# A change to a kernel

A Trainium2 kernel in raw Bass. Each change is traced through the code before it is run; then its result is given, and at the end why.

## The inputs

The reference program's inputs, by name, type and shape:

~~~text
x: float32 [8, 256, 128]
cond_256: float32 [8, 32]
L0_cond_rms_w: float32 [128]
L0_cond_wg_W: float32 [128, 8]
L0_cond_wg_b: float32 [8]
L0_cond_gg_W: float32 [32, 8]
L0_cond_gg_b: float32 [8]
L0_cond_W1: float32 [8, 128, 256]
L0_cond_b1: float32 [8, 256]
L0_cond_W2: float32 [8, 256, 256]
L0_cond_b2: float32 [8, 256]
L0_cond_W3: float32 [8, 256, 128]
L0_cond_b3: float32 [8, 128]
L1_cond_q_right: float32 [4, 32]
L1_cond_spectral_gate: float32 [1, 1, 1, 32]
~~~

## The kernel

This version passes the check below.

~~~python
from contextlib import ExitStack
import concourse.bass as bass
from concourse import mybir
F32 = mybir.dt.float32
F16 = mybir.dt.float16
I32 = mybir.dt.int32
ALU = mybir.AluOpType
ACT = mybir.ActivationFunctionType
X_AXIS = mybir.AxisListType.X
P = 128
BATCH, SEQ, H = 8, 256, 128
TOKENS = BATCH * SEQ
COLS = TOKENS // P
E, M, G = 8, 256, 32
TOP_K = 2
PAIRS = TOP_K * COLS
MC = M // P
UNROLL = 6
NOW = 3
NUM_TILES = (TOP_K * TOKENS + E * (P - 1)) // P
TABLE = NUM_TILES + 1
QUAT = 4
QD = H // QUAT
CHUNKS = 4
CPC = COLS // CHUNKS
LAST_PARTS = [(0, 4), (4, 8), (8, 12), (12, 14), (14, 16)]
ACT_SQUARES = 1
X_BANKS = [0, 1, 6, 7]
ROT_BANKS = [6, 7, 0, 1]
MASK = -3.0e38
HOT_PARTS = 8
DVE_PARTS = 5
PART = PAIRS // HOT_PARTS
GATHERS_AHEAD = 7
EPS_RMS = 1e-6
EPS_QUAT = 1e-8
LEFT_PIECES = [(0, 4, 4, 0, True, 1), (1, 1, 3, 1, True, -1), (5, 5, 3, 0, False, 1),
               (7, 2, 2, 2, True, 1), (14, 1, 1, 1, True, 1), (11, 2, 2, 1, True, -1), (6, 1, 1, 3, True, -1)]
RIGHT_PIECES = [(0, 4, 4, 0, True, 1), (1, 1, 3, 1, True, -1), (5, 5, 3, 0, False, 1),
                (7, 2, 2, 2, True, -1), (14, 1, 1, 1, True, -1), (11, 2, 2, 1, True, 1), (6, 1, 1, 3, True, 1)]
B1_AT = 0
W1_AT = B1_AT + MC
B2_AT = W1_AT + M
W2_AT = B2_AT + MC
EARLY_COLS = W2_AT + MC * M
W3_AT, B3_AT = 0, MC * H
LATE_COLS = B3_AT + H
EXPERT_COLS = EARLY_COLS + LATE_COLS
FIRST_STEADY = UNROLL - 2
LAST_STEP = NUM_TILES
STEADY_TRIPS = (NUM_TILES - 2 - FIRST_STEADY) // UNROLL
PEEL_AFTER = FIRST_STEADY + STEADY_TRIPS * UNROLL
ROWS = -(-NUM_TILES // UNROLL)
LOOP_WARM_UPS = 20
WARM_UPS = 16
def live(t):
    return not isinstance(t, int) or 0 <= t < NUM_TILES
def transposes_last(i):
    return isinstance(i, int) and i < 2
def wait_count(engine, semaphore, count):
    if isinstance(count, int) and count <= 0:
        return
    engine.wait_ge(semaphore, count)
def moe_rotation(nc, x, cond, rms_w, wg_w, wg_b, gg_w, gg_b, w1, b1, w2, b2, w3, b3,
                 q_right, gate, out):
    y_rows = nc.dram_tensor("y_rows", (TOP_K * TOKENS + TABLE * P, H), F32, kind="Internal").ap()
    with ExitStack() as ctx:
        def sb(name, shape, dt=F32):
            return ctx.enter_context(nc.sbuf_tensor(name, shape, dt))
        def ps(name, shape):
            return ctx.enter_context(nc.psum_tensor(name, shape, F32))
        def sem(name):
            return ctx.enter_context(nc.semaphore(name))
        x_sb = sb("x_sb", [P, COLS, H])
        w3_sb = sb("w3_sb", [P, E * MC, H])
        b12_sb = sb("b12_sb", [2 * E * MC, P])
        b3_sb = sb("b3_sb", [E, H])
        rms_sb = sb("rms_sb", [H, 1])
        wg_sb = sb("wg_sb", [H, E])
        gate_b_sb = sb("gate_b_sb", [1, 2, E])
        gg_sb = sb("gg_sb", [G, E])
        cond_t = sb("cond_t", [G, BATCH])
        qr_t = sb("qr_t", [QD, QUAT])
        gate_t = sb("gate_t", [QD, 1])
        ident = sb("ident", [P, P])
        before = sb("before", [P, P], F16)
        ones16 = sb("ones16", [P, P], F16)
        ones_row = sb("ones_row", [1, P])
        lane_i = sb("lane_i", [P, P], I32)
        lane16 = sb("lane16", [P, P], F16)
        rev_e_i = sb("rev_e_i", [P, E], I32)
        rev_e = sb("rev_e", [P, E])
        minus16 = sb("minus16", [P, P], F16)
        token1_i = sb("token1_i", [P, COLS], I32)
        token1 = sb("token1", [P, COLS])
        spare_i = sb("spare_i", [P, TABLE], I32)
        spare = sb("spare", [P, TABLE])
        tiles_i = sb("tiles_i", [1, ROWS * UNROLL], I32)
        tiles_f = sb("tiles_f", [1, ROWS * UNROLL])
        zeros_e = sb("zeros_e", [P, E])
        x_sq = sb("x_sq", [P, COLS, H])
        x_t = sb("x_t", [H, COLS, P])
        wg_rms = sb("wg_rms", [H, E])
        cond_rep = sb("cond_rep", [G, BATCH, COLS])
        var = sb("var", [P, COLS])
        rms = sb("rms", [P, COLS])
        rstd = sb("rstd", [P, COLS])
        logits = sb("logits", [P, COLS, E])
        best = sb("best", [P, TOP_K, COLS])
        rest = sb("rest", [P, COLS, E])
        scaled_bias = sb("scaled_bias", [P, COLS, E])
        off_best = sb("off_best", [P, COLS, E])
        best_off = sb("best_off", [P, TOP_K, COLS])
        shifted = sb("shifted", [P, COLS, E])
        shifted_best = sb("shifted_best", [P, TOP_K, COLS])
        exp_best = sb("exp_best", [P, TOP_K, COLS])
        expv = sb("expv", [P, COLS, E])
        row_sum = sb("row_sum", [P, COLS])
        weight = sb("weight", [P, TOP_K, COLS])
        key = sb("key", [P, COLS, E])
        key_max = sb("key_max", [P, COLS])
        chosen = sb("chosen", [P, TOP_K, COLS, E])
        picks = sb("picks", [P, E, COLS], F16)
        picks_before = sb("picks_before", [P, E * COLS + 1], F16)
        zeros16 = sb("zeros16", [P, E * COLS], F16)
        count_up = sb("count_up", [P, E], I32)
        tile_count = sb("tile_count", [P, E], I32)
        tile_bound = sb("tile_bound", [P, E + 1])
        position = sb("position", [P, E, COLS])
        pos_chosen = sb("pos_chosen", [P, TOP_K, COLS, E])
        slot_i = sb("slot_i", [P, PAIRS], I32)
        lane_of_i = sb("lane_of_i", [P, PAIRS], I32)
        tile_of_i = sb("tile_of_i", [P, PAIRS], I32)
        neg_lane = sb("neg_lane", [P, PAIRS])
        lane_off = sb("lane_off", [P, PAIRS - DVE_PARTS * PART, P], F16)
        lane_hot = sb("lane_hot", [P, PAIRS, P], F16)
        tile_is = sb("tile_is", [P, PAIRS, TABLE], F16)
        tile_hot = sb("tile_hot", [P, PAIRS, TABLE], F16)
        second = sb("second", [P, TABLE])
        filled = sb("filled", [P, TABLE])
        is_second = sb("is_second", [P, TABLE])
        is_unused = sb("is_unused", [P, TABLE])
        row_1 = sb("row_1", [P, TABLE])
        gather_f = sb("gather_f", [P, TABLE])
        gather_row = sb("gather_row", [P, TABLE], I32)
        scatter_row = sb("scatter_row", [P, TABLE], I32)
        ended = sb("ended", [1, ROWS * UNROLL, E])
        expert_f = sb("expert_f", [1, ROWS * UNROLL])
        tile_col = sb("tile_col", [1, ROWS * UNROLL], I32)
        warm = sb("warm", [P, 1])
        q_sq = sb("q_sq", [QD, BATCH + QUAT])
        q_norm = sb("q_norm", [QD, 2])
        q_root = sb("q_root", [QD, 2])
        q_inv = sb("q_inv", [QD, 2])
        gate_inv = sb("gate_inv", [QD, 1])
        left = sb("left", [QD, QUAT * QUAT])
        right_t = sb("right_t", [QD, QUAT * QUAT])
        lr_prod = sb("lr_prod", [QD, QUAT, QUAT, QUAT])
        lr_sum = sb("lr_sum", [QD, QUAT, QUAT])
        coef = sb("coef", [QD, QUAT, QUAT])
        rot0 = sb("rot0", [H, H])
        rot = sb("rot", [H, H])
        w3_t = sb("w3_t", [H, E * MC, P])
        b3_t = sb("b3_t", [H, E])
        b3_cols = sb("b3_cols", [H, E, P])
        experts = sb("experts", [P, E, EXPERT_COLS])
        early_now = sb("early_now", [P, NOW, EARLY_COLS])
        late_now = sb("late_now", [P, UNROLL, LATE_COLS])
        x_g = sb("x_g", [P, UNROLL, H])
        x_gt = sb("x_gt", [H, P])
        h1_t = sb("h1_t", [P, 2, MC, P])
        h2_t = sb("h2_t", [P, MC, P])
        y = sb("y", [P, UNROLL, H])
        y_back = sb("y_back", [P, TOP_K, COLS, H])
        weight_diag = sb("weight_diag", [P, COLS, P])
        out_sb = sb("out_sb", [P, COLS, H])
        bank = [ps(f"bank{n}", [P, 512]) for n in range(8)]
        s_x = [sem(f"x_loaded{g}") for g in range(CHUNKS)]
        s_router_in, s_quat_in = sem("router_weights_loaded"), sem("quaternions_loaded")
        s_bias_in, s_b3_in = sem("gate_biases_loaded"), sem("b3_loaded")
        s_w12, s_w3, s_b12 = sem("w1_w2_loaded"), sem("w3_loaded"), sem("b1_b2_loaded")
        s_b12tp, s_b12t = sem("b1_b2_transposed"), sem("b1_b2_placed")
        s_const = sem("constants_made")
        s_pool = sem("pool_steps")
        s_signed = sem("quaternion_signs_placed")
        s_sq = sem("x_squared")
        s_tr = sem("x_transposed")
        s_xt = sem("x_t_copied")
        s_wgr = sem("wg_rms_made")
        s_bias = sem("gate_bias_done")
        s_logit = sem("logits_done")
        s_var, s_rms, s_qn, s_qroot = sem("var_made"), sem("rms_made"), sem("q_norm_made"), sem("q_root_made")
        s_shift, s_exp, s_weight = sem("logits_shifted"), sem("exp_made"), sem("weights_made")
        s_pick = sem("picks_made")
        s_rank, s_count = sem("ranks_done"), sem("picks_counted")
        s_dve = sem("router_steps")
        s_slot, s_lane_hot, s_tile_is, s_tile_hot = (sem("slots_made"), sem("lanes_one_hot"), sem("tiles_compared"),
                                                     sem("tiles_one_hot"))
        s_neg_lane, s_lane_off, s_act_hot = sem("lanes_negated"), sem("lanes_subtracted"), sem("last_lanes_one_hot")
        s_inv = sem("slots_inverted")
        s_tables, s_row = sem("tables_made"), sem("tile_rows_made")
        s_rot = sem("rotation_made")
        s_w3tp, s_w3t = sem("w3_transposed"), sem("w3_t_copied")
        s_w3rp, s_w3r = sem("w3_rotated"), sem("w3_rot_copied")
        s_b3tp, s_b3t, s_b3rp, s_b3r = sem("b3_transposed"), sem("b3_spread"), sem("b3_rotated"), sem("b3_rows_copied")
        s_gather = [sem(f"gathered{n}") for n in range(UNROLL)]
        s_early, s_late = sem("early_weights_fetched"), sem("late_weights_fetched")
        s_t0, s_xgt = sem("tile_transposed"), sem("tile_t_copied")
        s_l1, s_h1t = sem("layer1_done"), sem("h1_ready")
        s_l2, s_h2t = sem("layer2_half_done"), sem("h2_half_ready")
        s_l3, s_y = sem("layer3_done"), sem("y_ready")
        s_scatter = [sem(f"scattered{n}") for n in range(UNROLL)]
        s_back = [[sem(f"y{k}_loaded{g}") for g in range(len(LAST_PARTS))] for k in range(TOP_K)]
        s_diag, s_first, s_out, s_store = (sem("weight_diagonals_made"), sem("first_choice_added"), sem("out_made"),
                                           sem("stored"))
        block = ctx.enter_context(nc.Block())
        x_rows = x.rearrange("b s h -> (b s) h")
        x_pc = x_rows.rearrange("(p c) h -> p c h", c=COLS)
        out_pc = out.rearrange("b s h -> (b s) h").rearrange("(p c) h -> p c h", c=COLS)
        def chunk(g):
            return slice(g * CPC, (g + 1) * CPC)
        def out_psum(g, c):
            at = (c - LAST_PARTS[g][0]) * H
            return bank[(7 + g) % 8][:, at:at + H]
        @block.sync
        def _(sp):
            def load_x(g):
                sp.dma_start(x_sb[:, chunk(g), :], x_pc[:, chunk(g), :]).then_inc(s_x[g], 16)
            for g in range(CHUNKS):
                load_x(g)
            sp.dma_start(cond_t[:, :], cond.rearrange("b g -> g b"),
                         allow_slow_non_contiguous=True).then_inc(s_quat_in, 16)
            sp.dma_start(qr_t[:, :], q_right.rearrange("q d -> d q"),
                         allow_slow_non_contiguous=True).then_inc(s_quat_in, 16)
            sp.dma_start(gate_t[:, :], gate.rearrange("a b c d -> d (a b c)")).then_inc(s_quat_in, 16)
            sp.dma_start(gg_sb[:, :], gg_w).then_inc(s_bias_in, 16)
            sp.dma_start(gate_b_sb[:, 0, :], wg_b.rearrange("(a e) -> a e", a=1)).then_inc(s_bias_in, 16)
            sp.dma_start(gate_b_sb[:, 1, :], gg_b.rearrange("(a e) -> a e", a=1)).then_inc(s_bias_in, 16)
            sp.dma_start(b3_sb[:, :], b3).then_inc(s_b3_in, 16)
            for layer, b in enumerate((b1, b2)):
                sp.dma_start(b12_sb[layer * E * MC:(layer + 1) * E * MC, :],
                             b.rearrange("e (c p) -> (e c) p", p=P)).then_inc(s_b12, 16)
            sp.dma_start(w3_sb[:, :, :], w3.rearrange("e (c p) h -> p (e c) h", p=P)).then_inc(s_w3, 16)
            sp.dma_start(experts[:, :, W1_AT:W1_AT + M], w1.rearrange("e h m -> h e m")).then_inc(s_w12, 16)
            for c in range(MC):
                at = W2_AT + c * M
                sp.dma_start(experts[:, :, at:at + M],
                             w2[:, c * P:(c + 1) * P, :].rearrange("e p m -> p e m")).then_inc(s_w12, 16)
            for n in range(UNROLL):
                sp.wait_ge(s_scatter[n], 16 * len(range(n, NUM_TILES, UNROLL)))
            y_pc = y_rows[0:TOP_K * TOKENS, :].rearrange("(k p c) h -> p k c h", k=TOP_K, c=COLS)
            for g, (a, b) in enumerate(LAST_PARTS):
                for k in range(TOP_K):
                    sp.dma_start(y_back[:, k, a:b, :], y_pc[:, k, a:b, :]).then_inc(s_back[k][g], 16)
            for g, (a, b) in enumerate(LAST_PARTS):
                sp.wait_ge(s_out, g + 1)
                sp.dma_start(out_pc[:, a:b, :], out_sb[:, a:b, :]).then_inc(s_store, 16)
            sp.wait_ge(s_store, 16 * len(LAST_PARTS))
        @block.gpsimd
        def _(pool):
            pool.memset(ident[:, :], 0.0).then_inc(s_pool, 1)
            pool.wait_ge(s_pool, 1)
            pool.affine_select(out=ident[:, :], in_=ident[:, :], compare_op=ALU.not_equal, fill=1.0,
                               base=0, pattern=[[-1, P]], channel_multiplier=1).then_inc(s_const, 1)
            pool.wait_ge(s_quat_in, 16 * 3)
            pool.tensor_copy(cond_rep[:, :, :], cond_t[:, :].unsqueeze(2).to_broadcast([G, BATCH, COLS]))
            pool.memset(ones_row[:, :], 1.0).then_inc(s_const, 1)
            for table, q, pieces in ((left, cond_t, LEFT_PIECES), (right_t, qr_t, RIGHT_PIECES)):
                for first, stride, count, component, moves, sign in pieces:
                    source = q[:, component:component + count] if moves else \
                        q[:, component:component + 1].to_broadcast([QD, count])
                    last = pool.tensor_scalar(table[:, first:first + stride * (count - 1) + 1:stride], source,
                                              float(sign), None, ALU.mult)
            last.then_inc(s_signed, 1)
            pool.iota(rev_e_i[:, :], pattern=[[-1, E]], base=E, channel_multiplier=0)
            pool.memset(before[:, :], 1.0).then_inc(s_pool, 1)
            pool.wait_ge(s_pool, 2)
            pool.tensor_copy(rev_e[:, :], rev_e_i[:, :]).then_inc(s_const, 1)
            pool.affine_select(out=before[:, :], in_=before[:, :], compare_op=ALU.is_ge, fill=0.0,
                               base=-1, pattern=[[1, P]], channel_multiplier=-1)
            pool.memset(ones16[:, :], 1.0)
            pool.memset(minus16[:, :], -1.0)
            pool.memset(zeros16[:, :], 0.0)
            pool.memset(zeros_e[:, :], 0.0)
            pool.memset(picks_before[:, 0:1], 0.0)
            pool.memset(tile_bound[:, 0:1], 0.0)
            pool.iota(lane_i[:, :], pattern=[[1, P]], base=0, channel_multiplier=0)
            pool.iota(token1_i[:, :], pattern=[[1, COLS]], base=1, channel_multiplier=COLS)
            pool.iota(tiles_i[:, :], pattern=[[1, ROWS * UNROLL]], base=0, channel_multiplier=0)
            pool.iota(spare_i[:, :], pattern=[[P, TABLE]], base=TOP_K * TOKENS + 1,
                      channel_multiplier=1).then_inc(s_pool, 1)
            pool.wait_ge(s_pool, 3)
            pool.tensor_copy(lane16[:, :], lane_i[:, :])
            pool.tensor_copy(token1[:, :], token1_i[:, :])
            pool.tensor_copy(tiles_f[:, :], tiles_i[:, :])
            pool.tensor_copy(spare[:, :], spare_i[:, :]).then_inc(s_const, 1)
            for k in range(TOP_K):
                pairs = slice(k * COLS, (k + 1) * COLS)
                pool.wait_ge(s_tile_is, k + 1)
                pool.tensor_tensor(tile_hot[:, pairs, :], tile_is[:, pairs, :],
                                   token1[:, :].unsqueeze(2).to_broadcast([P, COLS, TABLE]),
                                   ALU.mult).then_inc(s_tile_hot, 1)
            def gather(t):
                wait_count(pool, s_t0, t - UNROLL + 1)
                pool.indirect_dma_start(
                    out=x_g[:, t % UNROLL, :], out_offset=None, in_=x_rows,
                    in_offset=bass.IndirectOffsetOnAxis(ap=gather_row[:, t:t + 1], axis=0),
                ).then_inc(s_gather[t % UNROLL], 16)
            def scatter(t):
                pool.wait_ge(s_y, t + 1)
                pool.indirect_dma_start(
                    out=y_rows, out_offset=bass.IndirectOffsetOnAxis(ap=scatter_row[:, t:t + 1], axis=0),
                    in_=y[:, t % UNROLL, :], in_offset=None,
                ).then_inc(s_scatter[t % UNROLL], 16)
            pool.wait_ge(s_tables, 1)
            for t in range(NUM_TILES + GATHERS_AHEAD):
                if t < NUM_TILES:
                    gather(t)
                if t == 0:
                    pool.wait_ge(s_tables, 3)
                if t >= GATHERS_AHEAD:
                    scatter(t - GATHERS_AHEAD)
        @block.scalar
        def _(act):
            act.dma_start(wg_sb[:, :], wg_w).then_inc(s_router_in, 16)
            act.dma_start(rms_sb[:, :], rms_w.rearrange("(h a) -> h a", a=1)).then_inc(s_router_in, 16)
            act.wait_ge(s_const, 1)
            act.activation(warm[:, :], ident[:, 0:1], ACT.Sqrt)
            for g in range(CHUNKS):
                if g < ACT_SQUARES:
                    act.wait_ge(s_x[g], 16)
                    act.activation(x_sq[:, chunk(g), :], x_sb[:, chunk(g), :], ACT.Square).then_inc(s_sq, 1)
                act.wait_ge(s_tr, g + 1)
                act.activation(x_t[:, chunk(g), :], bank[X_BANKS[g]][:, :], ACT.Copy).then_inc(s_xt, 1)
            act.wait_ge(s_var, 1)
            act.activation(rms[:, :], var[:, :], ACT.Sqrt).then_inc(s_rms, 1)
            act.wait_ge(s_qn, 1)
            act.activation(q_root[:, :], q_norm[:, :], ACT.Sqrt).then_inc(s_qroot, 1)
            act.wait_ge(s_b12tp, 1)
            for layer, at in enumerate((B1_AT, B2_AT)):
                act.activation(experts[:, :, at:at + MC],
                               bank[0][:, layer * E * MC:(layer + 1) * E * MC].rearrange("p (e c) -> p e c", c=MC),
                               ACT.Copy).then_inc(s_b12t, 1)
            act.wait_ge(s_b3tp, 1)
            act.activation(b3_t[:, :], bank[1][:, 0:E], ACT.Copy).then_inc(s_b3t, 1)
            act.wait_ge(s_b3t, 1)
            act.activation(b3_cols[:, :, :], b3_t[:, :].unsqueeze(2).to_broadcast([H, E, P]),
                           ACT.Copy).then_inc(s_b3t, 1)
            for g in range(CHUNKS):
                act.wait_ge(s_w3tp, g + 1)
                act.activation(w3_t[:, chunk(g), :], bank[6 + g % 2][:, :], ACT.Copy).then_inc(s_w3t, 1)
            act.wait_ge(s_shift, 2)
            act.activation(expv[:, :, :], shifted[:, :, :], ACT.Exp)
            act.activation(exp_best[:, :, :], shifted_best[:, :, :], ACT.Exp).then_inc(s_exp, 1)
            for g in range(CHUNKS):
                act.wait_ge(s_w3rp, g + 1)
                at = EARLY_COLS + W3_AT
                act.activation(experts[:, g * E // CHUNKS:(g + 1) * E // CHUNKS, at:at + MC * H],
                               bank[ROT_BANKS[g]][:, :].rearrange("p (e n) -> p e n", n=MC * H),
                               ACT.Copy).then_inc(s_w3r, 1)
            act.wait_ge(s_neg_lane, 1)
            for n in range(DVE_PARTS, HOT_PARTS):
                for k in range(n * PART, (n + 1) * PART):
                    last = act.activation(lane_off[:, k - DVE_PARTS * PART, :], lane16[:, :], ACT.Abs,
                                          bias=neg_lane[:, k:k + 1])
                last.then_inc(s_lane_off, 1)
                act.wait_ge(s_lane_off, n - DVE_PARTS + 1)
                act.activation(lane_hot[:, n * PART:(n + 1) * PART, :],
                               lane_off[:, (n - DVE_PARTS) * PART:(n - DVE_PARTS + 1) * PART, :],
                               ACT.Relu, scale=-1.0, bias=1.0).then_inc(s_act_hot, 1)
            for g in range(2):
                act.wait_ge(s_b3rp, g + 1)
                at = EARLY_COLS + B3_AT
                act.activation(experts[:, 4 * g:4 * g + 4, at:at + H],
                               bank[ROT_BANKS[g]][:, :].rearrange("p (e h) -> p e h", h=H), ACT.Copy).then_inc(s_b3r, 1)
            def relu1(t, u):
                act.wait_ge(s_l1, t + 1)
                for c in range(MC):
                    last = act.activation(h1_t[:, u % 2, c, :], bank[1 + u % 2][:, c * P:(c + 1) * P], ACT.Relu,
                                          bias=early_now[:, u % NOW, B1_AT + c:B1_AT + c + 1])
                last.then_inc(s_h1t, 1)
            def copy_tile_t(t, u):
                act.wait_ge(s_t0, t + 1)
                act.activation(x_gt[:, :], bank[0][:, 0:P], ACT.Copy).then_inc(s_xgt, 1)
            def relu2(t, u):
                for c in range(MC):
                    act.wait_ge(s_l2, t * MC + (c + 1))
                    act.activation(h2_t[:, c, :], bank[3 + c][:, 0:P], ACT.Relu,
                                   bias=early_now[:, u % NOW, B2_AT + c:B2_AT + c + 1]).then_inc(s_h2t, 1)
            def step(i, u):
                if live(i + 1):
                    relu1(i + 1, u + 1)
                if live(i + 2) and not transposes_last(i):
                    copy_tile_t(i + 2, u + 2)
                if live(i):
                    relu2(i, u)
                if live(i + 2) and transposes_last(i):
                    copy_tile_t(i + 2, u + 2)
            for i in range(-2, FIRST_STEADY):
                step(i, i)
            with act.Fori(0, STEADY_TRIPS) as n:
                for u in range(FIRST_STEADY, FIRST_STEADY + UNROLL):
                    step(n * UNROLL + u, u)
            for i in range(PEEL_AFTER, LAST_STEP + 1):
                step(i, i)
        @block.vector
        def _(dve):
            steps = [0]
            def step(instruction, filler=None):
                steps[0] += 1
                instruction.then_inc(s_dve, 1)
                if filler is not None:
                    filler()
                dve.wait_ge(s_dve, steps[0])
            def over_e(ap):
                return ap.unsqueeze(2).to_broadcast([P, COLS, E])
            dve.wait_ge(s_router_in, 16 * 2)
            dve.tensor_scalar(wg_rms[:, :], wg_sb[:, :], rms_sb[:, :], None, ALU.mult).then_inc(s_wgr, 1)
            for g in range(CHUNKS):
                if g >= ACT_SQUARES:
                    dve.wait_ge(s_x[g], 16)
                    dve.tensor_tensor(x_sq[:, chunk(g), :], x_sb[:, chunk(g), :], x_sb[:, chunk(g), :],
                                      ALU.mult).then_inc(s_sq, 1)
                dve.wait_ge(s_sq, g + 1)
                last = dve.tensor_reduce(var[:, chunk(g)], x_sq[:, chunk(g), :], X_AXIS, ALU.add)
            step(last)
            dve.tensor_scalar(var[:, :], var[:, :], 1.0 / H, EPS_RMS, ALU.mult, ALU.add).then_inc(s_var, 1)
            dve.wait_ge(s_quat_in, 16 * 3)
            dve.tensor_tensor(q_sq[:, 0:BATCH], cond_t[:, :], cond_t[:, :], ALU.mult)
            step(dve.tensor_tensor(q_sq[:, BATCH:], qr_t[:, :], qr_t[:, :], ALU.mult))
            dve.tensor_reduce(q_norm[:, 0:1], q_sq[:, 0:BATCH], X_AXIS, ALU.add)
            step(dve.tensor_reduce(q_norm[:, 1:2], q_sq[:, BATCH:], X_AXIS, ALU.add))
            dve.tensor_scalar(q_norm[:, :], q_norm[:, :], EPS_QUAT, None, ALU.add).then_inc(s_qn, 1)
            dve.wait_ge(s_rms, 1)
            dve.wait_ge(s_bias, 1)
            step(dve.tensor_tensor(scaled_bias[:, :, :], bank[3][:, 0:E].unsqueeze(1).to_broadcast([P, COLS, E]),
                                   over_e(rms[:, :]), ALU.mult))
            dve.wait_ge(s_logit, 1)
            step(dve.tensor_tensor(logits[:, :, :], bank[2][:, 0:P].rearrange("p (c e) -> p c e", e=E),
                                   scaled_bias[:, :, :], ALU.add))
            dve.wait_ge(s_const, 3)
            rev = rev_e[:, :].unsqueeze(1).to_broadcast([P, COLS, E])
            def pick(k, source, fillers):
                step(dve.tensor_reduce(best[:, k, :], source[:, :, :], X_AXIS, ALU.max), fillers[0])
                step(dve.tensor_tensor(key[:, :, :], source[:, :, :], over_e(best[:, k, :]), ALU.is_equal), fillers[1])
                step(dve.tensor_tensor(key[:, :, :], key[:, :, :], rev, ALU.mult), fillers[2])
                step(dve.tensor_reduce(key_max[:, :], key[:, :, :], X_AXIS, ALU.max), fillers[3])
                step(dve.tensor_tensor(chosen[:, k, :, :], rev, over_e(key_max[:, :]), ALU.is_equal), fillers[4])
            def spread(j):
                return dve.tensor_tensor(rot0[QD * j:QD * (j + 1), :].rearrange("p (i d) -> p i d", i=QUAT),
                                         ident[0:QD, 0:QD].unsqueeze(1).to_broadcast([QD, QUAT, QD]),
                                         coef[:, j, :].unsqueeze(2).to_broadcast([QD, QUAT, QD]), ALU.mult)
            def quaternion_product():
                dve.wait_ge(s_signed, 1)
                dve.tensor_tensor(
                    lr_prod[:, :, :, :],
                    left[:, :].rearrange("d (i k) -> d i k", k=QUAT).unsqueeze(1).to_broadcast([QD, QUAT, QUAT, QUAT]),
                    right_t[:, :].rearrange("d (j k) -> d j k", k=QUAT).unsqueeze(2).to_broadcast([QD, QUAT, QUAT, QUAT]),
                    ALU.mult)
            def invert_norms():
                dve.wait_ge(s_qroot, 1)
                dve.reciprocal(q_inv[:, :], q_root[:, :])
            pick(0, logits, [
                lambda: dve.reciprocal(rstd[:, :], rms[:, :]),
                lambda: dve.tensor_tensor(off_best[:, :, :], logits[:, :, :], over_e(best[:, 0, :]), ALU.subtract),
                lambda: (invert_norms(), quaternion_product()),
                lambda: dve.tensor_tensor(shifted[:, :, :], off_best[:, :, :], over_e(rstd[:, :]),
                                          ALU.mult).then_inc(s_shift, 1),
                lambda: (dve.tensor_reduce(lr_sum[:, :, :], lr_prod[:, :, :, :], X_AXIS, ALU.add),
                         dve.tensor_tensor(gate_inv[:, :], q_inv[:, 1:2], gate_t[:, :], ALU.mult))])
            step(dve.scalar_tensor_tensor(out=rest[:, :, :], in0=chosen[:, 0, :, :], scalar=MASK,
                                          in1=logits[:, :, :], op0=ALU.mult, op1=ALU.add))
            pick(1, rest, [
                lambda: dve.tensor_scalar(coef[:, :, :], lr_sum[:, :, :], q_inv[:, 0:1], gate_inv[:, :],
                                          ALU.mult, ALU.mult),
                lambda: dve.tensor_tensor(best_off[:, :, :], best[:, :, :],
                                          best[:, 0, :].unsqueeze(1).to_broadcast([P, TOP_K, COLS]), ALU.subtract),
                lambda: (spread(0), spread(1)),
                lambda: dve.tensor_tensor(shifted_best[:, :, :], best_off[:, :, :],
                                          rstd[:, :].unsqueeze(1).to_broadcast([P, TOP_K, COLS]),
                                          ALU.mult).then_inc(s_shift, 1),
                lambda: (spread(2), spread(3))])
            step(dve.tensor_tensor(picks[:, :, :].rearrange("p e c -> p c e"), chosen[:, 0, :, :],
                                   chosen[:, 1, :, :], ALU.add))
            dve.wait_ge(s_const, 4)
            dve.tensor_tensor_scan(picks_before[:, 1:], picks[:, :, :].rearrange("p e c -> p (e c)"),
                                   zeros16[:, :], 0.0, ALU.add, ALU.add).then_inc(s_pick, 1)
            dve.tensor_tensor(rot[:, :], rot0[:, :], ident[:, :], ALU.add).then_inc(s_rot, 1)
            dve.wait_ge(s_count, 1)
            step(dve.tensor_scalar(count_up[:, :], bank[4][:, 0:E], float(P - 1), None, ALU.add))
            step(dve.tensor_scalar(tile_count[:, :], count_up[:, :], P.bit_length() - 1, None, ALU.arith_shift_right))
            step(dve.tensor_tensor_scan(tile_bound[:, 1:], tile_count[:, :], zeros_e[:, :], 0.0, ALU.add, ALU.add))
            dve.wait_ge(s_rank, 1)
            step(dve.scalar_tensor_tensor(
                out=position[:, :, :], in0=tile_bound[:, 0:E].unsqueeze(2).to_broadcast([P, E, COLS]),
                scalar=float(P), in1=bank[5][:, 0:P].rearrange("p (e c) -> p e c", e=E),
                op0=ALU.mult, op1=ALU.add))
            step(dve.tensor_tensor(
                pos_chosen[:, :, :, :], chosen[:, :, :, :],
                position[:, :, :].rearrange("p e c -> p c e").unsqueeze(1).to_broadcast([P, TOP_K, COLS, E]), ALU.mult))
            step(dve.tensor_reduce(slot_i[:, :], pos_chosen[:, :, :, :].rearrange("p k c e -> p (k c) e"),
                                   X_AXIS, ALU.max))
            dve.tensor_scalar(tile_of_i[:, :], slot_i[:, :], 7, None, ALU.arith_shift_right).then_inc(s_slot, 1)
            dve.tensor_scalar(lane_of_i[:, :], slot_i[:, :], P - 1, None, ALU.bitwise_and).then_inc(s_slot, 1)
            dve.wait_ge(s_slot, 2)
            dve.tensor_scalar(neg_lane[:, :], lane_of_i[:, :], -1.0, None, ALU.mult).then_inc(s_neg_lane, 1)
            for k in range(TOP_K):
                pairs = slice(k * COLS, (k + 1) * COLS)
                dve.tensor_tensor(tile_is[:, pairs, :],
                                  lane16[:, 0:TABLE].unsqueeze(1).to_broadcast([P, COLS, TABLE]),
                                  tile_of_i[:, pairs].unsqueeze(2).to_broadcast([P, COLS, TABLE]),
                                  ALU.is_equal).then_inc(s_tile_is, 1)
            for n in range(DVE_PARTS):
                pairs = slice(n * PART, (n + 1) * PART)
                shape = [P, PART, P]
                dve.tensor_tensor(lane_hot[:, pairs, :], lane16[:, :].unsqueeze(1).to_broadcast(shape),
                                  lane_of_i[:, pairs].unsqueeze(2).to_broadcast(shape),
                                  ALU.is_equal).then_inc(s_lane_hot, 1)
            dve.wait_ge(s_inv, 1)
            step(dve.tensor_copy(second[:, :], bank[3][:, 0:TABLE]))
            step(dve.tensor_tensor(filled[:, :], bank[2][:, 0:TABLE], second[:, :], ALU.add))
            dve.tensor_scalar(gather_row[:, :], filled[:, :], -1.0, 0.0, ALU.add, ALU.max).then_inc(s_tables, 1)
            dve.tensor_scalar(is_second[:, :], second[:, :], 0.0, float(TOKENS), ALU.is_gt, ALU.mult)
            step(dve.scalar_tensor_tensor(out=is_unused[:, :], in0=filled[:, :], scalar=0.0, in1=spare[:, :],
                                          op0=ALU.is_equal, op1=ALU.mult))
            dve.tensor_tensor(row_1[:, :], filled[:, :], is_second[:, :], ALU.add).then_inc(s_tables, 1)
            dve.wait_ge(s_tables, 2)
            dve.scalar_tensor_tensor(out=scatter_row[:, :], in0=row_1[:, :], scalar=-1.0, in1=is_unused[:, :],
                                     op0=ALU.add, op1=ALU.add).then_inc(s_tables, 1)
            step(dve.tensor_tensor(ended[:, :, :], tiles_f[:, :].unsqueeze(2).to_broadcast([1, ROWS * UNROLL, E]),
                              tile_bound[0:1, 1:].unsqueeze(1).to_broadcast([1, ROWS * UNROLL, E]), ALU.is_ge))
            step(dve.tensor_reduce(expert_f[:, :], ended[:, :, :], X_AXIS, ALU.add))
            dve.tensor_scalar(tile_col[:, :], expert_f[:, :], float(E - 1), float(EXPERT_COLS),
                              ALU.min, ALU.mult).then_inc(s_row, 1)
            def fetch_early(t, u, expert_col):
                wait_count(dve, s_h2t, (t - (NOW - 1)) * MC)
                dve.tensor_copy(early_now[:, u % NOW, :],
                                experts_flat[:, bass.ds(expert_col, EARLY_COLS)]).then_inc(s_early, 1)
            def bias3(t, u, lap):
                dve.wait_ge(s_l3, t + 1)
                wait_count(dve, s_late, t + 1)
                wait_count(dve, s_scatter[u % UNROLL], 16 * lap)
                dve.tensor_tensor(y[:, u % UNROLL, :], bank[5 + u % 2][:, 0:H], late_now[:, u % UNROLL, B3_AT:B3_AT + H],
                                  ALU.add).then_inc(s_y, 1)
            def fetch_late(t, u, expert_col):
                if u == 0:
                    dve.wait_ge(s_w3r, CHUNKS)
                    dve.wait_ge(s_b3r, 2)
                wait_count(dve, s_y, t - (UNROLL - 1))
                dve.tensor_copy(late_now[:, u % UNROLL, :],
                                experts_flat[:, bass.ds(expert_col + EARLY_COLS, LATE_COLS)]).then_inc(s_late, 1)
            def step_tiles(i, u, lap, expert_col):
                if live(i + 2):
                    fetch_early(i + 2, u + 2, expert_col)
                if live(i - 1):
                    bias3(i - 1, u - 1, lap)
                if live(i + 2):
                    fetch_late(i + 2, u + 2, expert_col)
            dve.wait_ge(s_row, 1)
            dve.wait_ge(s_w12, 16 * 3)
            dve.wait_ge(s_b12t, 2)
            experts_flat = experts[:, :, :].rearrange("p e n -> p (e n)")
            now, ahead = [[dve.alloc_register(f"{name}{k}") for k in range(UNROLL)] for name in ("now", "ahead")]
            def column(register):
                return dve.snap(register, min_val=0, max_val=(E - 1) * EXPERT_COLS)
            dve.reg_load(now, tile_col[0:1, 0:UNROLL])
            dve.reg_load(ahead, tile_col[0:1, UNROLL:2 * UNROLL])
            for i in range(-2, FIRST_STEADY):
                step_tiles(i, i, (i - 1) // UNROLL, column(now[i + 2]))
            dve.wait_ge(s_exp, 1)
            step(dve.tensor_reduce(row_sum[:, :], expv[:, :, :], X_AXIS, ALU.add))
            step(dve.reciprocal(row_sum[:, :], row_sum[:, :]))
            dve.tensor_tensor(weight[:, :, :], exp_best[:, :, :],
                              row_sum[:, :].unsqueeze(1).to_broadcast([P, TOP_K, COLS]),
                              ALU.mult).then_inc(s_weight, 1)
            for k in range(UNROLL):
                dve.reg_mov(now[k], ahead[k])
            with dve.Fori(0, STEADY_TRIPS) as n:
                for k in range(UNROLL):
                    step_tiles(n * UNROLL + (FIRST_STEADY + k), FIRST_STEADY + k, n + (FIRST_STEADY + k - 1) // UNROLL,
                               column(now[k]))
                    if k == 1:
                        dve.reg_load(ahead, tile_col[0:1, bass.ds(n * UNROLL + 2 * UNROLL, UNROLL)])
                for k in range(UNROLL):
                    dve.reg_mov(now[k], ahead[k])
            for i in range(PEEL_AFTER, LAST_STEP + 1):
                step_tiles(i, i, (i - 1) // UNROLL, column(now[(i + 2) % UNROLL]))
            dve.wait_ge(s_weight, 1)
            for c in range(COLS):
                dve.tensor_scalar(weight_diag[:, c, :], ident[:, :], weight[:, 0, c:c + 1], None,
                                  ALU.mult).then_inc(s_diag, 1)
            for g, (a, b) in enumerate(LAST_PARTS):
                dve.wait_ge(s_back[1][g], 16)
                dve.wait_ge(s_first, g + 1)
                for c in range(a, b):
                    last = dve.scalar_tensor_tensor(out=out_sb[:, c, :], in0=y_back[:, 1, c, :],
                                                    scalar=weight[:, 1, c:c + 1], in1=out_psum(g, c),
                                                    op0=ALU.mult, op1=ALU.add)
                last.then_inc(s_out, 1)
        @block.tensor
        def _(pe):
            def transpose_x(g):
                pe.wait_ge(s_x[g], 16)
                for j in range(CPC):
                    last = pe.transpose(bank[X_BANKS[g]][:, j * P:(j + 1) * P], x_sb[:, g * CPC + j, :], ident[:, :])
                last.then_inc(s_tr, 1)
            def gate_logits(g):
                pe.wait_ge(s_xt, g + 1)
                for c in range(g * CPC, (g + 1) * CPC):
                    last = pe.matmul(bank[2][:, c * E:(c + 1) * E], x_t[:, c, :], wg_rms[:, :],
                                     start=True, stop=True)
                return last
            def keep_busy(count):
                for n in range(count):
                    pe.transpose(bank[7][:, 0:P], ident[:, :], ident[:, :])
            pe.wait_ge(s_const, 1)
            keep_busy(WARM_UPS)
            transpose_x(0)
            transpose_x(1)
            pe.wait_ge(s_wgr, 1)
            gate_logits(0)
            transpose_x(2)
            gate_logits(1)
            transpose_x(3)
            gate_logits(2)
            pe.wait_ge(s_bias_in, 16 * 3)
            pe.wait_ge(s_const, 2)
            pe.matmul(bank[3][:, 0:E], cond_rep[:, :, :].rearrange("g b c -> g (b c)"), gg_sb[:, :],
                      start=True, stop=False)
            pe.matmul(bank[3][:, 0:E], ones_row[:, :], gate_b_sb[:, 0, :], start=False, stop=False)
            pe.matmul(bank[3][:, 0:E], ones_row[:, :], gate_b_sb[:, 1, :], start=False, stop=True).then_inc(s_bias, 1)
            gate_logits(3).then_inc(s_logit, 1)
            pe.wait_ge(s_b3_in, 16)
            pe.transpose(bank[1][:, 0:E], b3_sb[:, :], ident[0:E, 0:E]).then_inc(s_b3tp, 1)
            pe.wait_ge(s_b12, 16 * 2)
            pe.transpose(bank[0][:, 0:2 * E * MC], b12_sb[:, :], ident[0:2 * E * MC, 0:2 * E * MC]).then_inc(s_b12tp, 1)
            pe.wait_ge(s_w3, 16)
            for g in range(CHUNKS):
                wait_count(pe, s_w3t, g - 1)
                for j in range(CPC):
                    last = pe.transpose(bank[6 + g % 2][:, j * P:(j + 1) * P], w3_sb[:, g * CPC + j, :], ident[:, :])
                last.then_inc(s_w3tp, 1)
            pe.wait_ge(s_const, 4)
            pe.wait_ge(s_pick, 1)
            at_start = picks_before[:, 0:E * COLS:COLS]
            pe.matmul(bank[4][:, 0:E], ones16[:, :], picks_before[:, COLS::COLS], start=True, stop=False)
            pe.matmul(bank[4][:, 0:E], minus16[:, :], at_start, start=False, stop=True).then_inc(s_count, 1)
            pe.matmul(bank[5][:, 0:P], before[:, :], picks[:, :, :].rearrange("p e c -> p (e c)"),
                      start=True, stop=False)
            pe.matmul(bank[5][:, 0:P], ones16[:, :], picks_before[:, 0:E * COLS], start=False, stop=False)
            pe.matmul(bank[5][:, 0:P].rearrange("p (e c) -> p e c", e=E), minus16[:, :],
                      at_start.unsqueeze(2).to_broadcast([P, E, COLS]), start=False, stop=True).then_inc(s_rank, 1)
            pe.wait_ge(s_rot, 1)
            pe.wait_ge(s_w3t, CHUNKS)
            pe.wait_ge(s_b12t, 2)
            for g in range(CHUNKS):
                for j in range(CPC):
                    last = pe.matmul(bank[ROT_BANKS[g]][:, j * P:(j + 1) * P], w3_t[:, g * CPC + j, :], rot[:, :],
                                     start=True, stop=True)
                last.then_inc(s_w3rp, 1)
            pe.wait_ge(s_b3t, 2)
            for g in range(2):
                pe.wait_ge(s_w3r, g + 1)
                for j in range(4):
                    last = pe.matmul(bank[ROT_BANKS[g]][:, j * H:(j + 1) * H], b3_cols[:, 4 * g + j, :], rot[:, :],
                                     start=True, stop=True)
                last.then_inc(s_b3rp, 1)
            for n in range(PAIRS):
                part, first = divmod(n, PART)
                if first == 0:
                    if part < DVE_PARTS:
                        pe.wait_ge(s_lane_hot, part + 1)
                    else:
                        pe.wait_ge(s_act_hot, part - DVE_PARTS + 1)
                if n % COLS == 0:
                    pe.wait_ge(s_tile_hot, n // COLS + 1)
                last = pe.matmul(bank[2 + n // COLS][:, 0:TABLE], lane_hot[:, n, :], tile_hot[:, n, :],
                                 start=n % COLS == 0, stop=n % COLS == COLS - 1)
            last.then_inc(s_inv, 1)
            pe.wait_ge(s_b3r, 2)
            keep_busy(LOOP_WARM_UPS)
            def transpose_tile(t, u, lap):
                pe.wait_ge(s_gather[u % UNROLL], 16 * (lap + 1))
                pe.transpose(bank[0][:, 0:P], x_g[:, u % UNROLL, :], ident[:, :]).then_inc(s_t0, 1)
            def layer1(t, u):
                pe.wait_ge(s_early, t + 1)
                pe.wait_ge(s_xgt, t + 1)
                for m in range(MC):
                    at = W1_AT + m * P
                    last = pe.matmul(bank[1 + u % 2][:, m * P:(m + 1) * P], early_now[:, u % NOW, at:at + P], x_gt[:, :],
                                     start=True, stop=True)
                last.then_inc(s_l1, 1)
            def layer2(t, u):
                pe.wait_ge(s_h1t, t + 1)
                for m in range(MC):
                    for c in range(MC):
                        at = W2_AT + c * M + m * P
                        last = pe.matmul(bank[3 + m][:, 0:P], early_now[:, u % NOW, at:at + P], h1_t[:, u % 2, c, :],
                                         start=c == 0, stop=c == MC - 1)
                    last.then_inc(s_l2, 1)
            def layer3(t, u):
                pe.wait_ge(s_late, t + 1)
                wait_count(pe, s_y, t - 1)
                for c in range(MC):
                    pe.wait_ge(s_h2t, t * MC + (c + 1))
                    at = W3_AT + c * H
                    last = pe.matmul(bank[5 + u % 2][:, 0:H], h2_t[:, c, :], late_now[:, u % UNROLL, at:at + H],
                                     start=c == 0, stop=c == MC - 1)
                last.then_inc(s_l3, 1)
            def step(i, u, lap):
                if live(i + 1):
                    layer1(i + 1, u + 1)
                if live(i - 1):
                    layer3(i - 1, u - 1)
                if live(i + 2) and not transposes_last(i):
                    transpose_tile(i + 2, u + 2, lap)
                if live(i):
                    layer2(i, u)
                if live(i + 2) and transposes_last(i):
                    transpose_tile(i + 2, u + 2, lap)
            for i in range(-2, FIRST_STEADY):
                step(i, i, (i + 2) // UNROLL)
            with pe.Fori(0, STEADY_TRIPS) as n:
                for u in range(FIRST_STEADY, FIRST_STEADY + UNROLL):
                    step(n * UNROLL + u, u, n + (u + 2) // UNROLL)
            for i in range(PEEL_AFTER, LAST_STEP + 1):
                step(i, i, (i + 2) // UNROLL)
            for g, (a, b) in enumerate(LAST_PARTS):
                for c in range(a, b):
                    pe.matmul(out_psum(g, c), x_t[:, c, :], rot[:, :], start=c == a, stop=False)
            for g, (a, b) in enumerate(LAST_PARTS):
                pe.wait_ge(s_back[0][g], 16)
                for c in range(a, b):
                    pe.wait_ge(s_diag, c + 1)
                    last = pe.matmul(out_psum(g, c), weight_diag[:, c, :], y_back[:, 0, c, :],
                                     start=False, stop=c == b - 1)
                last.then_inc(s_first, 1)
INPUTS = ["x", "cond_256", "L0_cond_rms_w", "L0_cond_wg_W", "L0_cond_wg_b", "L0_cond_gg_W", "L0_cond_gg_b",
          "L0_cond_W1", "L0_cond_b1", "L0_cond_W2", "L0_cond_b2", "L0_cond_W3", "L0_cond_b3",
          "L1_cond_q_right", "L1_cond_spectral_gate"]
def kernel(**inputs):
    import numpy as np
    import concourse.bacc as bacc
    from concourse.bass_utils import run_bass_kernel_spmd
    nc = bacc.Bacc("TRN2", target_bir_lowering=False, num_devices=1)
    arrays, args = {}, []
    for name in INPUTS:
        a = np.ascontiguousarray(inputs[name])
        arrays[f"in_{name}"] = a
        args.append(nc.dram_tensor(f"in_{name}", a.shape, mybir.dt.from_np(a.dtype), kind="ExternalInput").ap())
    out = nc.dram_tensor("out_rotated", (BATCH, SEQ, H), F32, kind="ExternalOutput").ap()
    moe_rotation(nc, *args, out)
    result = run_bass_kernel_spmd(nc, [arrays], core_ids=[0])
    return result.results[0]["out_rotated"]
~~~

## The check

Each version is built for the chip and then run in the instruction-level simulator with its race detector on. The run must end, and the outputs must be finite and agree with the reference within bounds. A version can fail by a data race, a semaphore race, a deadlock, NaN or inf, wrong values, a read of memory that it has not written, or a refusal by the build. The simulator fills memory that was never written with NaN and refuses most reads of bytes that still belong to an earlier tile.

## Change 1, to the kernel above

~~~diff
--- before.py
+++ after.py
@@ -29,7 +29,7 @@
 ROT_BANKS = [6, 7, 0, 1]
 MASK = -3.0e38
 HOT_PARTS = 8
-DVE_PARTS = 5
+DVE_PARTS = 6
 PART = PAIRS // HOT_PARTS
 GATHERS_AHEAD = 7
 EPS_RMS = 1e-6
@@ -51,7 +51,6 @@
 STEADY_TRIPS = (NUM_TILES - 2 - FIRST_STEADY) // UNROLL
 PEEL_AFTER = FIRST_STEADY + STEADY_TRIPS * UNROLL
 ROWS = -(-NUM_TILES // UNROLL)
-LOOP_WARM_UPS = 20
 WARM_UPS = 16
 def live(t):
     return not isinstance(t, int) or 0 <= t < NUM_TILES
@@ -352,12 +351,6 @@
             act.wait_ge(s_shift, 2)
             act.activation(expv[:, :, :], shifted[:, :, :], ACT.Exp)
             act.activation(exp_best[:, :, :], shifted_best[:, :, :], ACT.Exp).then_inc(s_exp, 1)
-            for g in range(CHUNKS):
-                act.wait_ge(s_w3rp, g + 1)
-                at = EARLY_COLS + W3_AT
-                act.activation(experts[:, g * E // CHUNKS:(g + 1) * E // CHUNKS, at:at + MC * H],
-                               bank[ROT_BANKS[g]][:, :].rearrange("p (e n) -> p e n", n=MC * H),
-                               ACT.Copy).then_inc(s_w3r, 1)
             act.wait_ge(s_neg_lane, 1)
             for n in range(DVE_PARTS, HOT_PARTS):
                 for k in range(n * PART, (n + 1) * PART):
@@ -368,6 +361,12 @@
                 act.activation(lane_hot[:, n * PART:(n + 1) * PART, :],
                                lane_off[:, (n - DVE_PARTS) * PART:(n - DVE_PARTS + 1) * PART, :],
                                ACT.Relu, scale=-1.0, bias=1.0).then_inc(s_act_hot, 1)
+            for g in range(CHUNKS):
+                act.wait_ge(s_w3rp, g + 1)
+                at = EARLY_COLS + W3_AT
+                act.activation(experts[:, g * E // CHUNKS:(g + 1) * E // CHUNKS, at:at + MC * H],
+                               bank[ROT_BANKS[g]][:, :].rearrange("p (e n) -> p e n", n=MC * H),
+                               ACT.Copy).then_inc(s_w3r, 1)
             for g in range(2):
                 act.wait_ge(s_b3rp, g + 1)
                 at = EARLY_COLS + B3_AT
@@ -658,13 +657,6 @@
                     last = pe.matmul(bank[ROT_BANKS[g]][:, j * P:(j + 1) * P], w3_t[:, g * CPC + j, :], rot[:, :],
                                      start=True, stop=True)
                 last.then_inc(s_w3rp, 1)
-            pe.wait_ge(s_b3t, 2)
-            for g in range(2):
-                pe.wait_ge(s_w3r, g + 1)
-                for j in range(4):
-                    last = pe.matmul(bank[ROT_BANKS[g]][:, j * H:(j + 1) * H], b3_cols[:, 4 * g + j, :], rot[:, :],
-                                     start=True, stop=True)
-                last.then_inc(s_b3rp, 1)
             for n in range(PAIRS):
                 part, first = divmod(n, PART)
                 if first == 0:
@@ -677,8 +669,13 @@
                 last = pe.matmul(bank[2 + n // COLS][:, 0:TABLE], lane_hot[:, n, :], tile_hot[:, n, :],
                                  start=n % COLS == 0, stop=n % COLS == COLS - 1)
             last.then_inc(s_inv, 1)
-            pe.wait_ge(s_b3r, 2)
-            keep_busy(LOOP_WARM_UPS)
+            pe.wait_ge(s_b3t, 2)
+            for g in range(2):
+                pe.wait_ge(s_w3r, g + 1)
+                for j in range(4):
+                    last = pe.matmul(bank[ROT_BANKS[g]][:, j * H:(j + 1) * H], b3_cols[:, 4 * g + j, :], rot[:, :],
+                                     start=True, stop=True)
+                last.then_inc(s_b3rp, 1)
             def transpose_tile(t, u, lap):
                 pe.wait_ge(s_gather[u % UNROLL], 16 * (lap + 1))
                 pe.transpose(bank[0][:, 0:P], x_g[:, u % UNROLL, :], ident[:, :]).then_inc(s_t0, 1)
@@ -718,6 +715,7 @@
                     layer2(i, u)
                 if live(i + 2) and transposes_last(i):
                     transpose_tile(i + 2, u + 2, lap)
+            pe.wait_ge(s_w3r, CHUNKS)
             for i in range(-2, FIRST_STEADY):
                 step(i, i, (i + 2) // UNROLL)
             with pe.Fori(0, STEADY_TRIPS) as n:
~~~

### Trace

1. Hunks in order.
 - `DVE_PARTS` 5→6: touches `lane_off`'s shape, the `s_lane_hot`/`s_act_hot` counts, and which engine fills `lane_hot`.
 - `LOOP_WARM_UPS` is deleted.
 - ACT: the four `s_w3r` copies (banks 6, 7, 0, 1 into `experts`) move from before `s_neg_lane` to after the one-hot loop.
 - PE: the b3 rotation (banks 6, 7, `s_b3rp`) moves from before the inversion to after it.
 - PE: `wait_ge(s_b3r, 2)` and `keep_busy(LOOP_WARM_UPS)` (bank 7) go.
 - PE: `wait_ge(s_w3r, CHUNKS)` is added before the tile steps.

2. Split of the one-hots. `PAIRS` = 32 and `PART` = 4. DVE now does n = 0..5, pairs 0..23, giving `s_lane_hot` 6. ACT does n = 6, 7, with `lane_off` of [128, 8, 128]: n = 6 uses rows 0..3, n = 7 rows 4..7. `act.wait_ge(s_lane_off, n - DVE_PARTS + 1)` waits for 1, then 2. PE waits for `s_lane_hot` 1..6 on parts 0..5 and `s_act_hot` 1, 2 on parts 6, 7. All 32 pairs are written once, and each is waited for.

3. Inputs of the ACT one-hots. They read `neg_lane` and `lane16`. `act.wait_ge(s_neg_lane, 1)` still precedes them, and DVE passed `s_const` 4 before making `neg_lane`, so Pool's `lane16` copy is covered too.

4. Does ACT's new order close a cycle? ACT needs `s_neg_lane`, which DVE reaches after `s_count` and `s_rank`; PE posts both before the w3 rotation. PE's rotation waits for `s_rot`, `s_w3t` 4 and `s_b12t` 2, all posted ahead of the moved ACT code, and no `s_w3r`. PE then takes the inversion, which needs DVE, Pool and ACT one-hots, none depending on `s_w3r` or `s_b3rp`. ACT then copies w3 (`s_w3rp` 1..4 already issued), PE does b3 behind `s_w3r` 1 and 2, and ACT posts `s_b3r`. DVE's `fetch_late` waits for 4 and 2 only afterwards. The waits form a line, so there is no deadlock here.

5. Banks during the longer hold. Banks 6, 7, 0, 1 keep rotated w3 through the inversion. The inversion writes `bank[2 + n // COLS]`: bank 2 for n = 0..15, bank 3 for n = 16..31. Their old readers on DVE, `scaled_bias` and `logits`, finished before `s_pick`, for which PE has waited. Nothing overwrites the held banks.

6. b3 over banks 6 and 7. `pe.wait_ge(s_w3r, g + 1)` gives 1 before bank 6 and 2 before bank 7, so each ACT read has completed. Meanwhile ACT may read banks 0 and 1 and DVE banks 2 and 3; these are other banks, so the collision that the Trainium skill's PSUM page describes does not arise. `b3_cols` is covered by `s_b3t` 2.

7. Does losing `s_b3r` on PE let a tile write meet ACT's b3 read? Tile transposes write bank 0 and layer1 banks 1 and 2; banks 0 and 1 were read by w3 copies 2 and 3, closed by `pe.wait_ge(s_w3r, CHUNKS)`. Bank 6 is first rewritten by `layer3(1, 1)`, which has `pe.wait_ge(s_late, t + 1)`, that is 2. DVE's first `fetch_late(0, 0, …)` has u = 0 and executes `dve.wait_ge(s_b3r, 2)` before posting `s_late` 1. So both b3 reads precede layer3. Bank 7 is next used by `out_psum(0, c)`, after every layer3. Removing `keep_busy` removes bank 7's only other writer in between.

8. `bank[2]` and `bank[3]` after `s_inv`: DVE reads them before `fetch_early`. `layer1(1)` into bank 2 waits for `s_early` 2, and `layer2(0)` into bank 3 follows `s_h1t` 1, which follows layer1(0). Closed by `s_early`.

9. `experts` while ACT writes late columns. `fetch_early(0)` can now run during w3 copies. It reads `EARLY_COLS` from e·`EXPERT_COLS`; ACT writes from `EARLY_COLS` up in each expert's row. With `tile_col` a multiple of `EXPERT_COLS`, capped at expert 7, the bytes are disjoint. `fetch_late(0)` waits for `s_w3r` 4 and `s_b3r` 2, so late columns are complete. Steady u + 2 runs 6..11 and needs no repeat.

10. Names and operands. `LOOP_WARM_UPS` had one use, now removed; `WARM_UPS` stays. No new operand form appears. `s_w3r` has ACT as its one incrementer, and all waits are monotone.

11. Weighing. The riskiest access is `layer3(1)` writing bank 6 without a direct `s_b3r` wait; the chain ACT → `s_b3r` → DVE → `s_late` → PE closes it. The bank 0 and 1 reuse is closed by the added `s_w3r` wait. No fault was found; the forecast is a pass.

Verdict before the run: it passes the check (chance of passing: 93 in 100).

### Result

The version passed the check.

## Why change 1 passed

A near version failed with a data race:

~~~text
PsumBankConflict: PSUM bank conflict (core 0): PE WRITE(bank0) and the earlier Activation READ(bank0) both use PSUM bank 0, partitions 0-31, and nothing orders them: the earlier instruction is Activation instruction #33 and engine PE is only synchronized with Activation instructions through #32.
Prior Instruction I-508 : ACT Activation wait:S[w3_rotated]>=3 out=[dt.float32@experts_set+5396:[[9248, 128], [1156, 2], [1, 256]]] in=[dt.float32@bank0_set:[[512, 128], [1, 512]], 0, 1, 0] func=ActivationFunctionType.Copy  update:S[w3_rot_copied]++1
[cut]
~~~

From that version to this one:

~~~diff
--- before.py
+++ after.py
@@ -716,4 +716,5 @@
                 if live(i + 2) and transposes_last(i):
                     transpose_tile(i + 2, u + 2, lap)
+            pe.wait_ge(s_w3r, CHUNKS)
             for i in range(-2, FIRST_STEADY):
                 step(i, i, (i + 2) // UNROLL)
~~~

The weak place is bank 0 at the start of the tile steps. ACT's third w3 copy (g = 2, `ROT_BANKS[2]` = 0) reads it, and PE's first `transpose_tile(0, 0, …)` overwrites it at i = -2. That transpose waits only for `s_gather[0]`, whose chain runs through `s_tables` and `s_inv`, none of which depends on `s_w3r`. The b3 rotation's `pe.wait_ge(s_w3r, g + 1)` reaches only 2, the copies of banks 6 and 7.

The added `pe.wait_ge(s_w3r, CHUNKS)` waits for all four copies. The near version differs by that line alone. Its message names PE's write of bank 0 and ACT's read with `wait:S[w3_rotated]>=3`, instruction #33, with PE synchronized only through #32: the second copy, s_w3r 2. In the kernel before the change, `pe.wait_ge(s_b3r, 2)` gave this order, and so did the inversion's waits for `s_act_hot`, since ACT posted both after all four w3 copies and its queue is strict FIFO.

Bank 1 has a second guard: `layer1` waits for `s_xgt`, which ACT posts after its w3 copies. The b3 read of bank 6 is ordered before `layer3(1, 1)` by `s_b3r`, then `s_late`.

The rule comes from the message and the Trainium skill's PSUM page: two engines on one bank and quadrant must be ordered. A chip run of the near version: not run.

The trace in hindsight. The forecast was right. Step 7 decided it: the bank 0 reuse is closed by `pe.wait_ge(s_w3r, CHUNKS)`, and the near version's conflict is on exactly that bank. The 6 and 2 one-hot split, the eight `lane_off` rows, banks 2 and 3 for the inversion, and bank 6 for `layer3(1, 1)` all recount. The pass settles in the simulator the doubts on deadlock (step 4) and on the `s_late` chain. No step rests on left-out lines.

To carry over. When a wait on a later signal of a strict-FIFO engine is removed or the block that raises it is moved, list every earlier read that wait also covered, and check the next writer of each PSUM bank for a wait that reaches the last of those reads.
